# A change to a kernel

A Trainium2 kernel in raw Bass. Each change is traced through the code before it is run; then its result is given, and at the end why.

## The inputs

From the reference program:

~~~python
kernel_name = 'mk_adj_ffn_d1_adj_r2_c6b4ce'
_drawn_inputs = setup_inputs
def setup_inputs(seed: int=0):
    np.random.seed(seed)
    _w = jnp.asarray
    def _rec_inputs():
        import jax
        import jax.numpy as jnp
        _gk = jax.random.key(seed)
        x = -0.0002928 + 1 * jax.random.normal(jax.random.fold_in(_gk, 1), (32, 256, 128), jnp.float32)
        _a = jax.random.bernoulli(jax.random.fold_in(_gk, 2), 0.03125, (32, 256, 256))
        _a = jnp.logical_or(_a, jnp.swapaxes(_a, -1, -2))
        _a = jnp.logical_or(_a, jnp.eye(256, dtype=bool))
        _af = _a.astype(jnp.float32)
        adj = _af
        return (x, adj)
    x, adj = _rec_inputs()
    def _L0_gnn_setup():
        import jax, jax.numpy as jnp
        import numpy as np
        B, N, D_IN, D_OUT = (16, 512, 128, 128)
        NEG_INF = -9000000000000000.0
        LRELU_SLOPE = 0.2
        key = jax.random.key(seed)
        k1, k2, k3, k4 = jax.random.split(key, 4)
        x = jax.random.normal(k1, (B, N, D_IN), dtype=jnp.float32)
        adj_matrix = jax.random.randint(k2, (B, N, N), 0, 2).astype(jnp.float32)
        w_lim = float(np.sqrt(6.0 / (D_IN + D_OUT)))
        a_lim = float(np.sqrt(6.0 / (2 * D_OUT + 1)))
        W = jax.random.uniform(k3, (D_IN, D_OUT), minval=-w_lim, maxval=w_lim, dtype=jnp.float32)
        a = jax.random.uniform(k4, (2 * D_OUT, 1), minval=-a_lim, maxval=a_lim, dtype=jnp.float32)
        return {'x': x, 'adj_matrix': adj_matrix, 'W': W, 'a': a}
    _L0_gnn_all = _L0_gnn_setup()
    _L0_gnn_in = {k: v for k, v in _L0_gnn_all.items() if k in ('W', 'a')}
    del _L0_gnn_all
    def _L0_ffn_setup():
        import jax, jax.numpy as jnp
        import numpy as np
        TOP_K = 2
        key = jax.random.key(seed)
        ks = jax.random.split(key, 4)
        B, L, D, H, E = (8, 2048, 128, 512, 8)
        s = 0.02
        return {'x': jax.random.normal(ks[0], (B, L, D), jnp.float32), 'Wg': jax.random.normal(ks[1], (D, E), jnp.float32) * s, 'bg': jnp.zeros((E,), jnp.float32), 'W1': jax.random.normal(ks[2], (E, D, H), jnp.float32) * s, 'b1': jnp.zeros((E, H), jnp.float32), 'W2': jax.random.normal(ks[3], (E, H, D), jnp.float32) * s, 'b2': jnp.zeros((E, D), jnp.float32)}
    _L0_ffn_all = _L0_ffn_setup()
    _L0_ffn_in = {k: v for k, v in _L0_ffn_all.items() if k in ('Wg', 'bg', 'W1', 'b1', 'W2', 'b2')}
    del _L0_ffn_all
    return {'x': x, 'adj': adj, 'L0_gnn_W': _L0_gnn_in['W'], 'L0_gnn_a': _L0_gnn_in['a'], 'L0_ffn_Wg': _L0_ffn_in['Wg'], 'L0_ffn_bg': _L0_ffn_in['bg'], 'L0_ffn_W1': _L0_ffn_in['W1'], 'L0_ffn_b1': _L0_ffn_in['b1'], 'L0_ffn_W2': _L0_ffn_in['W2'], 'L0_ffn_b2': _L0_ffn_in['b2']}
def setup_inputs(seed=0):
    import zlib
    import numpy as np
    out = dict(_drawn_inputs(seed))
    spreads = {'L0_ffn_bg': (0.0, 0.1), 'L0_ffn_b1': (0.0, 0.494), 'L0_ffn_b2': (0.0, 0.1)}
    factors = {}
    for name, (base, spread) in spreads.items():
        noise = np.random.default_rng([zlib.crc32(name.encode()), seed]).standard_normal(out[name].shape)
        drawn = base * np.exp(spread * noise) if base else spread * noise
        out[name] = jnp.asarray(drawn.astype(out[name].dtype))
    for name, factor in factors.items():
        out[name] = (out[name] * factor).astype(out[name].dtype)
    return out
~~~

## The kernel

This version passes the check below. Parts that the changes do not touch are left out, as marked.

~~~python
from contextlib import ExitStack
import concourse.bass as bass
from concourse import mybir
F32 = mybir.dt.float32
F32R = mybir.dt.float32r
BF16 = mybir.dt.bfloat16
I32 = mybir.dt.int32
U32 = mybir.dt.uint32
ALU = mybir.AluOpType
ACT = mybir.ActivationFunctionType
AX = mybir.AxisListType
P = 128
G, N, D = 32, 256, 128
T = N // P
E, H, K = 8, 512, 2
C = H // P
TOK = G * N
TILES = TOK // P
ROW = D + 2
STRIDE = TOK + P
SLOTS = TOK * K // P + E
# ... lines 22 to 26 left out
EPS = 1e-5
RING = 8
CH = 8
# ... lines 30 to 39 stand in the diff
    w1_hi w2_hi w1_lo w2_lo
    cnt_ready over_ready ntile_ready ntri_ready cumend_ready comp_ready eid_ready span_ready
    spanmul_ready rowsum_ready tab_f tab_ready pads_done dummy_done
    xt_ps xt_hi xt_lo up_ps biased gelu_done gt_ps gt_hi gt_lo down_ps y_half y_full y_scaled
    first_add second_add stored passed_pool passed_dve
""".split()
def build(nc, x, adj, W, a, Wg, bg, W1, b1, W2, b2, out):
    xs = nc.dram_tensor("routed_rows", (XS_ROWS, ROW), F32, kind="Internal").ap()
    ytok = nc.dram_tensor("expert_out", (K * TOK, D), F32, kind="Internal").ap()
    x_tiles = x.rearrange("g (t p) d -> p (g t) d", p=P)
    out_tiles = out.rearrange("g (t p) d -> p (g t) d", p=P)
    adj_tiles = adj.rearrange("g (t p) j -> g p t j", p=P)
    y_tiles = ytok.rearrange("(k n p) d -> k p n d", k=K, p=P)
    with ExitStack() as ctx:
# ... lines 54 to 60 stand in the diff
        y_in = [ctx.enter_context(nc.semaphore(f"y_in{i}")) for i in range(4)]
        bank = [ctx.enter_context(nc.psum_tensor(f"bank{i}", [P, 512], F32)) for i in range(8)]
        X = sb("X", [P, TILES + 4, D])
# ... lines 64 to 66 left out
        iota_e = sb("iota_e", [P, E])
# ... lines 68 to 73 left out
        bg_rep = sb("bg_rep", [P, E])
# ... lines 75 to 77 left out
        W1hi = sb("W1hi", [P, E * H], F32R)
        W1lo = sb("W1lo", [P, E * H], F32R)
        W2hl = sb("W2hl", [P, E * C, 2, D], F32R)
# ... lines 81 to 89 stand in the diff
        dst_sb = sb("dst_sb", [P, 2, N])
        relu_sb = sb("relu_sb", [P, 2, T, N])
        mask = sb("mask", [P, 2, T, N])
        e_sb = sb("e_sb", [P, 2, T, N])
        emax = sb("emax", [P, 2, T])
        nmax = sb("nmax", [P, 2, T])
        p_sb = sb("p_sb", [P, 2, T, N])
# ... lines 97 to 105 stand in the diff
        top = sb("top", [P, 2, T, 8])
        topi = sb("topi", [P, 2, T, 8], U32)
        pick = sb("pick", [P, 2, T, K])
        gap = sb("gap", [P, 2, 4, T])
        hot = sb("hot", [P, 2, T, K, E])
        sel = sb("sel", [P, 2, T, E], BF16)
        pos = sb("pos", [P, 2, T, E])
        posm = sb("posm", [P, 2, T, K, E])
        slot = sb("slot", [P, 2, T, K], I32)
        base = sb("base", [P, E])
        base0 = sb("base0", [P, E])
        dest = sb("dest", [P, T, K])
        eps_t = sb("eps_t", [P, 1])
# ... lines 119 to 143 left out
        xt = part(RING, ROW)
        xTh = sb("xTh", [P, 2, P], F32R)
# ... lines 146 to 148 left out
        gTh = sb("gTh", [P, 2, H], F32R)
        gTl = sb("gTl", [P, 2, H], F32R)
        ya = part(2, D)
        yb = part(2, D)
        ys = part(RING, D)
# ... lines 154 to 156 left out
        def ready(eng, name, g):
            eng.wait_ge(s[name], g + 1)
        def freed(eng, name, g, depth=2):
            if not isinstance(g, int) or g >= depth:
                eng.wait_ge(s[name], g + 1 - depth)
        def alone(eng):
            eng.sem_inc(s["passed_pool" if eng is nc.gpsimd else "passed_dve"], 1)
        def steps_of(eng, start, count, unroll, lag, step):
            for i in range(start):
                step(i, i % unroll)
            with eng.Fori(start, count - unroll + 1, unroll) as i0:
                for j in range(unroll):
                    step(i0 + j, j)
            for i in range(count, count + lag):
# ... lines 171 to 186 stand in the diff
            sp.dma_start(Wg_sb[:], Wg).then_inc(s["weights_in"], 16)
            sp.dma_start(bg_rep[:], bg.rearrange("(o e) -> o e", o=1).to_broadcast([P, E])).then_inc(s["weights_in"], 16)
            load_graph(1, 1)
            sp.dma_start(W1s.rearrange("p (e h) -> p e h", e=E), W1.rearrange("e d h -> d e h")).then_inc(s["ffn_weights_in"], 16)
            sp.dma_start(W2s, W2.rearrange("e (c p) d -> p (e c) d", p=P)).then_inc(s["ffn_weights_in"], 16)
# ... lines 192 to 233 left out
        def _(pool):
# ... lines 235 to 257 left out
            pool.iota(row0[:], pattern=[[P, SLOTS]], base=0, channel_multiplier=0,
                      allow_small_or_imprecise_dtypes=True)
# ... lines 260 to 265 stand in the diff
                    for k in range(K):
                        pool.indirect_dma_start(xs, bass.IndirectOffsetOnAxis(ap=slot[:, b, t, k:k + 1], axis=0),
                                                rows[:, b, t, k, :], None).then_inc(rows_sent[b], 16)
            steps_of(pool, 2, G, 2, 0, send_rows)
            def send_tile(i, b):
                ready(pool, "y_scaled", i)
                alone(pool)
                pool.indirect_dma_start(ytok, bass.IndirectOffsetOnAxis(ap=xt[:, b, D + 1:D + 2].bitcast(I32), axis=0),
                                        ys[:, b, :], None, bounds_check=SKIP - 1, oob_is_err=False
                                        ).then_inc(tile_out[b], 16)
            steps_of(pool, RING, SLOTS, RING, 0, send_tile)
        @block.tensor
        def _(pe):
# ... lines 279 to 284 left out
            def transpose_xhat(g, b):
                ready(pe, "xhat_ready", g)
                freed(pe, "xhat_t_sb", g, 1)
                for t in range(T):
                    m = nc.tensor.transpose(bank[0][:, t * P:(t + 1) * P], xhat[:, b, t, :], ident[:])
                m.then_inc(s["xhat_t_ps"], 1)
            def project(g, b):
# ... lines 292 to 298 left out
                nc.tensor.matmul(bank[2][:, 0:N], wa2[:], xhatT[:, b, :], start=True, stop=True).then_inc(s["dst_ps"], 1)
            def transpose_p(g, b):
                ready(pe, "p_ready", g)
                freed(pe, "p_t_sb", g, 1)
                for j in range(T):
                    for t in range(T):
                        m = nc.tensor.transpose(bank[3][:, j * N + t * P:j * N + (t + 1) * P],
                                                p_sb[:, b, t, j * P:(j + 1) * P], ident[:])
                m.then_inc(s["p_t_ps"], 1)
            def attend(g, b):
                ready(pe, "p_t_sb", g)
                freed(pe, "x1_ready", g, 1)
                for t in range(T):
                    for j in range(T):
                        m = nc.tensor.matmul(bank[4][:, t * D:(t + 1) * D], pT[:, b, j, t * P:(t + 1) * P],
                                             h_sb[:, b, j, 0:D], start=(j == 0), stop=(j == T - 1))
                m.then_inc(s["attn_ps"], 1)
            def transpose_xn(g, b):
                ready(pe, "rows_ready", g)
                freed(pe, "xn_t_sb", g, 1)
                for t in range(T):
                    m = nc.tensor.transpose(bank[5][:, t * P:(t + 1) * P], rows[:, b, t, 0, 0:D], ident[:])
                m.then_inc(s["xn_t_ps"], 1)
            def gate(g, b):
                ready(pe, "xn_t_sb", g)
                freed(pe, "logits_sb", g, 1)
                for t in range(T):
                    m = nc.tensor.matmul(bank[6][:, t * E:(t + 1) * E], xnT[:, b, t * P:(t + 1) * P], Wg_sb[:],
                                         start=True, stop=True)
                m.then_inc(s["logits_ps"], 1)
            def count(g, b):
# ... lines 330 to 335 left out
                nc.tensor.matmul(c[:, 2 * E:3 * E], ones[:], sel[:, b, 0, :], start=True, stop=False)
                nc.tensor.matmul(c[:, 2 * E:3 * E], ones[:], sel[:, b, 1, :], start=False, stop=True
# ... lines 338 to 357 stand in the diff
            pe.wait_ge(s["w1_lo"], G)
            pe.wait_ge(s["w2_lo"], G)
            def turn_x(i, b, r):
                pe.wait_ge(tile_in[r], (i - r) * 2 + 16)
                freed(pe, "xt_lo", i)
                nc.tensor.transpose(bank[b][:, 0:P], xt[:, r, 0:D], ident[:]).then_inc(s["xt_ps"], 1)
# ... lines 364 to 371 left out
                nc.tensor.matmul(o[:], xTl[:, b, :], hi, start=False, stop=True).then_inc(s["up_ps"], 1)
# ... lines 373 to 392 left out
            def expert_step(i, j):
# ... lines 394 to 400 left out
                if on(i, 3, SLOTS):
                    down(i - 3, 1 - b)
# ... lines 403 to 415 stand in the diff
                nc.scalar.activation(h_sb[:, b, :, :].rearrange("p t d -> p (t d)"), bank[1][:, 0:T * (D + 2)],
                                     ACT.Copy).then_inc(s["h_sb"], 1)
                ready(act, "dst_ps", g)
                freed(act, "e_sum", g)
                nc.scalar.activation(dst_sb[:, b, :], bank[2][:, 0:N], ACT.Copy, scale=SLOPE).then_inc(s["dst_sb"], 1)
                ready(act, "h_sb", g)
                for t in range(T):
# ... lines 423 to 436 stand in the diff
                nc.scalar.activation(dst, src, ACT.Copy).then_inc(s[done], 1)
            def gate_exp(g, b):
                ready(act, "gap_ready", g)
                nc.scalar.activation(gap[:, b, 1, :], gap[:, b, 0, :], ACT.Exp).then_inc(s["gap_exp"], 1)
            def split_weights(g):
                if isinstance(g, int) and g == 0:
                    act.wait_ge(s["ffn_weights_in"], 64)
                nc.scalar.activation(W1hi[:, bass.ds(g * P, P)], W1s[:, bass.ds(g * P, P)], ACT.Copy
                                     ).then_inc(s["w1_hi"], 1)
                nc.scalar.activation(W2hl[:, bass.ds(g, 1), 0, :].rearrange("p o d -> p (o d)"),
                                     W2s[:, bass.ds(g, 1), :].rearrange("p o d -> p (o d)"), ACT.Copy
# ... lines 448 to 502 stand in the diff
            dve.tensor_copy(base[:], base0[:]).then_inc(s["base_init"], 1)
            dve.wait_ge(s["wa_ps"], 1)
            dve.tensor_scalar(Waug[:, D:D + 2], bank[1][:, 0:2], 1.0 - SLOPE, None, ALU.mult).then_inc(s["wrep_ready"], 1)
            dve.tensor_copy(Waug[:, 0:D], Wsb[:]).then_inc(s["wa_sb"], 1)
# ... lines 507 to 558 stand in the diff
                for t in range(T):
# ... lines 560 to 669 stand in the diff
            dve.tensor_copy(base_i[:], base[0:1, :]).then_inc(s["tab_f"], 1)
            dve.wait_ge(s["cnt_ready"], 1)
            dve.tensor_tensor(over[:], cnt[:].rearrange("o (e x) -> o e x", x=1).to_broadcast([1, E, TILES]),
# ... lines 673 to 695 left out
            dve.tensor_scalar(eid_i[:, 0:SLOTS], eid[:], float(E - 1), None, ALU.min).then_inc(s["tab_f"], 1)
            dve.wait_ge(s["rowsum_ready"], 1)
            dve.tensor_tensor(row_i[:, 0:SLOTS], rowsum[:], row0[:], ALU.add).then_inc(s["tab_f"], 1)
            dve.wait_ge(s["tab_f"], 3)
# ... lines 700 to 705 stand in the diff
                                      ).then_inc(s["xt_lo"], 1)
                if on(i, 1, SLOTS):
                    n, q = i - 1, 1 - b
                    e = dve.value_load(eid_i[0:1, bass.ds(n, 1)], min_val=0, max_val=E - 1)
                    ready(dve, "up_ps", n)
                    freed(dve, "gelu_done", n)
# ... lines 712 to 733 stand in the diff
                dve.wait_ge(y_in[c % 4], 32 * (c // 4 + 1))
                dve.tensor_tensor(xc, xc, ybuf[:, (c % 4) * 2, :], ALU.add).then_inc(s["first_add"], 1)
                dve.wait_ge(s["first_add"], c + 1)
                dve.tensor_tensor(xc, xc, ybuf[:, (c % 4) * 2 + 1, :], ALU.add).then_inc(s["second_add"], 1)
# ... lines 738 to 753 left out
~~~

## The check

Each version is built for the chip and then run in the instruction-level simulator with its race detector on. The run must end, and the outputs must be finite and agree with the reference within bounds. A version can fail by a data race, a semaphore race, a deadlock, NaN or inf, wrong values, a read of memory that it has not written, or a refusal by the build. The simulator fills memory that was never written with NaN and refuses most reads of bytes that still belong to an earlier tile. The race detector takes semaphore waits and drains, with what follows from them, as order. Queue order serves between TensorE's matmuls and transposes, except in the row-tile case below; on another engine it does not order a compute instruction's write after an earlier compute instruction's read, whatever the distance. It also counts as data races, when nothing orders them, two engines on one PSUM bank and 32-partition quadrant, reads included; two matmuls from different row tiles of one tiling mode into one bank and quadrant; and two Pool instructions in which different Q7 cores both read or both write the same 16 partitions, the cores being counted from each operand's start partition. A wait on an engine's compute instruction covers its earlier compute instructions. Most reads of SBUF or PSUM bytes last written under another tensor's name are refused, padding included.

## Change 1, to the kernel above

~~~diff
--- before.py
+++ after.py
@@ -30,10 +30,10 @@
 NCH = TILES // CH
 SEMAPHORES = """
     consts_made ident_zero weights_in ffn_weights_in wt_ps wt_sb wa_ps wa_sb wrep_ready
-    ln1_stats ln1_mv ln1_log ln1_root ln1_n1 ln1_n2 ln1_rstd xhat_ready
-    xhat_t_ps xhat_t_sb h_ps dst_ps h_sb dst_sb relu_sb
+    ln1_stats ln2_stats moments_ready log_ready root_ready newton1 newton2 rstd_ready
+    shift_ready xhat_ready xhat_t_ps xhat_t_sb h_ps dst_ps h_sb dst_sb relu_sb
     mask_ready e_sum e_max negmax_ready p_ready rinv_ready p_t_ps p_t_sb attn_ps
-    x1_ready ln2_stats ln2_mv ln2_log ln2_root ln2_n1 ln2_n2 ln2_rstd rows_ready
+    x1_ready rows_ready
     xn_t_ps xn_t_sb logits_ps logits_sb top_ready index_ready picks_ready gap_ready gap_exp
     gate_den gate_first gates_ready onehot_ready sel_ready count_ps pos_ready posmask_ready
     slots_ready base_ready dest_ready dest_moved base_init dest_init
@@ -54,7 +54,8 @@
         def sb(name, shape, dt=F32):
             return ctx.enter_context(nc.sbuf_tensor(name, shape, dt))
         s = {n: ctx.enter_context(nc.semaphore(n)) for n in SEMAPHORES}
-        graph_in = [ctx.enter_context(nc.semaphore(f"graph_in{i}")) for i in range(2)]
+        x_in = [ctx.enter_context(nc.semaphore(f"x_in{i}")) for i in range(2)]
+        adj_in = [ctx.enter_context(nc.semaphore(f"adj_in{i}")) for i in range(2)]
         rows_sent = [ctx.enter_context(nc.semaphore(f"rows_sent{i}")) for i in range(2)]
         tile_in = [ctx.enter_context(nc.semaphore(f"tile_in{i}")) for i in range(RING)]
         tile_out = [ctx.enter_context(nc.semaphore(f"tile_out{i}")) for i in range(RING)]
@@ -81,9 +82,10 @@
         W1s = Wstage[:, 0, :]
         W2s = Wstage[:, 1, :].rearrange("p (b d) -> p b d", d=D)
         adj_sb = sb("adj_sb", [P, 2, T, N])
-        st1 = sb("st1", [P, 2, T, 6])
-        mv1 = sb("mv1", [P, 2, T, 2])
-        rt1 = sb("rt1", [P, 2, 4, T])
+        stat = sb("stat", [P, 2, 2, T, 6])
+        mean_var = sb("mean_var", [P, 2, 2, T, 2])
+        root = sb("root", [P, 2, 4, 2, T])
+        shift = sb("shift", [P, 2, T])
         xhat = sb("xhat", [P, 2, T, D])
         xhatT = sb("xhatT", [P, 2, N])
         h_sb = sb("h_sb", [P, 2, T, D + 2])
@@ -97,9 +99,6 @@
         psums = sb("psums", [P, 2, T])
         rinv = sb("rinv", [P, 2, T])
         pT = sb("pT", [P, 2, T, N])
-        st2 = sb("st2", [P, 2, T, 6])
-        mv2 = sb("mv2", [P, 2, T, 2])
-        rt2 = sb("rt2", [P, 2, 4, T])
         rows = sb("rows", [P, 2, T, K, ROW])
         xnT = sb("xnT", [P, 2, N])
         lg = sb("lg", [P, 2, T, E])
@@ -171,16 +170,21 @@
                 step(i, i % unroll)
         def on(i, lag, count):
             return not isinstance(i, int) or 0 <= i - lag < count
-        LAST = 4
-        FIRST = 6
+        def norms(u):
+            if not isinstance(u, int):
+                return slice(0, 2)
+            return slice(0 if u < G else 1, 2 if u >= 3 else 1)
+        LAST = 5
+        FIRST = 8
         block = ctx.enter_context(nc.Block())
         @block.sync
         def _(sp):
             def load_graph(g, b):
+                freed(sp, "ln1_stats", g)
+                sp.dma_start(X[:, bass.ds(g * T, T), :], x_tiles[:, bass.ds(g * T, T), :]).then_inc(x_in[b], 16)
                 freed(sp, "mask_ready", g)
                 sp.dma_start(adj_sb[:, b, :, :], adj_tiles[bass.ds(g, 1)].rearrange("o p t j -> (o p) t j")
-                             ).then_inc(graph_in[b], 16)
-                sp.dma_start(X[:, bass.ds(g * T, T), :], x_tiles[:, bass.ds(g * T, T), :]).then_inc(graph_in[b], 16)
+                             ).then_inc(adj_in[b], 16)
             load_graph(0, 0)
             sp.dma_start(Wsb[:], W).then_inc(s["weights_in"], 16)
             sp.dma_start(a_sb[:], a.rearrange("(k o) x -> o (k x)", k=2), allow_slow_non_contiguous=True).then_inc(s["weights_in"], 16)
@@ -260,6 +264,25 @@
             pool.iota(dest[:], pattern=[[P, T], [TOK, K]], base=0, channel_multiplier=1,
                       allow_small_or_imprecise_dtypes=True).then_inc(s["consts_made"], 1)
             def send_rows(g, b):
+                if not isinstance(g, int) or g >= 2:
+                    pool.wait_ge(rows_sent[b], (g - b) * 32)
+                if not isinstance(g, int) or g >= 1:
+                    pool.wait_ge(s["dest_moved"], g)
+                alone(pool)
+                pool.tensor_copy(rows[:, b, :, :, D + 1].bitcast(I32), dest[:]).then_inc(s["dest_ready"], 1)
+                ready(pool, "w1_hi", g)
+                alone(pool)
+                pool.tensor_tensor(W1lo[:, bass.ds(g * P, P)], W1s[:, bass.ds(g * P, P)],
+                                   W1hi[:, bass.ds(g * P, P)].bitcast(F32), ALU.subtract).then_inc(s["w1_lo"], 1)
+                ready(pool, "w2_hi", g)
+                alone(pool)
+                pool.tensor_tensor(W2hl[:, bass.ds(g, 1), 1, :].rearrange("p o d -> p (o d)"),
+                                   W2s[:, bass.ds(g, 1), :].rearrange("p o d -> p (o d)"),
+                                   W2hl[:, bass.ds(g, 1), 0, :].rearrange("p o d -> p (o d)").bitcast(F32),
+                                   ALU.subtract).then_inc(s["w2_lo"], 1)
+                ready(pool, "dest_ready", g)
+                alone(pool)
+                pool.tensor_scalar(dest[:], dest[:], float(N), None, ALU.add).then_inc(s["dest_moved"], 1)
                 ready(pool, "slots_ready", g)
                 alone(pool)
                 for t in range(T):
@@ -338,20 +361,20 @@
                                  ).then_inc(s["count_ps"], 1)
             def first_layer(i, j):
                 b = j % 2
-                if on(i, 0, G):
-                    transpose_xhat(i, b)
+                if on(i, 3, G):
+                    transpose_p(i - 3, 1 - b)
                 if on(i, 4, G):
-                    count(i - 4, b)
-                if on(i, 2, G):
-                    transpose_p(i - 2, b)
+                    transpose_xn(i - 4, b)
+                if on(i, 1, G):
+                    transpose_xhat(i - 1, 1 - b)
+                if on(i, 5, G):
+                    count(i - 5, 1 - b)
                 if on(i, 3, G):
-                    transpose_xn(i - 3, 1 - b)
-                if on(i, 0, G):
-                    project(i, b)
-                if on(i, 3, G):
-                    gate(i - 3, 1 - b)
-                if on(i, 2, G):
-                    attend(i - 2, b)
+                    attend(i - 3, 1 - b)
+                if on(i, 4, G):
+                    gate(i - 4, b)
+                if on(i, 1, G):
+                    project(i - 1, 1 - b)
             steps_of(pe, FIRST, G, 2, LAST, first_layer)
             pe.wait_ge(s["tab_ready"], 1)
             pe.wait_ge(s["base_ready"], G)
@@ -403,13 +426,26 @@
             steps_of(pe, RING, SLOTS, RING, 3, expert_step)
         @block.scalar
         def _(act):
+            nc.scalar.preload_act_table_set("natural_log_exp_and_others")
             act.wait_ge(s["wt_ps"], 1)
             nc.scalar.activation(WT[:], bank[0][:, 0:P], ACT.Copy).then_inc(s["wt_sb"], 1)
-            def root(g, b, mv, rt, stats, log, done):
-                ready(act, stats, g)
-                nc.scalar.activation(rt[:, b, 0, :], mv[:, b, :, 1], ACT.Ln, bias=eps_t[:, 0:1]).then_inc(s[log], 1)
-                ready(act, log, g)
-                nc.scalar.activation(rt[:, b, 1, :], rt[:, b, 0, :], ACT.Exp, scale=-0.5).then_inc(s[done], 1)
+            def roots(u, b, step):
+                n = norms(u)
+                if step == 0:
+                    ready(act, "moments_ready", u)
+                    nc.scalar.activation(root[:, b, 0, n, :], mean_var[:, b, n, :, 1], ACT.Ln, bias=eps_t[:, 0:1]
+                                         ).then_inc(s["log_ready"], 1)
+                else:
+                    ready(act, "log_ready", u)
+                    nc.scalar.activation(root[:, b, 1, n, :], root[:, b, 0, n, :], ACT.Exp, scale=-0.5
+                                         ).then_inc(s["root_ready"], 1)
+            def norm1(g, b):
+                ready(act, "shift_ready", g)
+                freed(act, "xhat_t_ps", g)
+                for t in range(T):
+                    m = nc.scalar.activation(xhat[:, b, t, :], X[:, bass.ds(g * T + t, 1), :].rearrange("p o d -> p (o d)"),
+                                             ACT.Identity, bias=shift[:, b, t:t + 1], scale=root[:, b, 2, 0, t:t + 1])
+                m.then_inc(s["xhat_ready"], 1)
             def take_scores(g, b):
                 ready(act, "h_ps", g)
                 freed(act, "attn_ps", g)
@@ -423,14 +459,15 @@
                     m = nc.scalar.activation(relu_sb[:, b, t, :], bank[2][:, 0:N], ACT.Relu,
                                              bias=h_sb[:, b, t, D:D + 1], scale=1.0 - SLOPE)
                 m.then_inc(s["relu_sb"], 1)
-            def exps(g, b):
-                ready(act, "negmax_ready", g)
-                freed(act, "p_t_ps", g)
-                freed(act, "rinv_ready", g)
-                for t in range(T):
-                    m = nc.scalar.activation(p_sb[:, b, t, :], e_sb[:, b, t, :], ACT.Exp, bias=nmax[:, b, t:t + 1],
-                                             accum_out=psums[:, b, t:t + 1])
-                m.then_inc(s["p_ready"], 1)
+            def exps(g, b, t):
+                if t == 0:
+                    ready(act, "negmax_ready", g)
+                    freed(act, "p_t_ps", g)
+                    freed(act, "rinv_ready", g)
+                m = nc.scalar.activation(p_sb[:, b, t, :], e_sb[:, b, t, :], ACT.Exp, bias=nmax[:, b, t:t + 1],
+                                         accum_out=psums[:, b, t:t + 1])
+                if t == T - 1:
+                    m.then_inc(s["p_ready"], 1)
             def copy_out(g, b, ps, dst, src, done, user):
                 ready(act, ps, g)
                 freed(act, user, g)
@@ -448,55 +485,55 @@
                                      ).then_inc(s["w2_hi"], 1)
             def first_layer(i, j):
                 b = j % 2
+                if on(i, 1, G + 3):
+                    roots(i - 1, 1 - b, 0)
                 if on(i, 3, G):
-                    root(i - 3, 1 - b, mv2, rt2, "ln2_mv", "ln2_log", "ln2_root")
-                if on(i, 0, G):
-                    root(i, b, mv1, rt1, "ln1_mv", "ln1_log", "ln1_root")
+                    exps(i - 3, 1 - b, 0)
+                if on(i, 1, G + 3):
+                    roots(i - 1, 1 - b, 1)
+                if on(i, 3, G):
+                    exps(i - 3, 1 - b, 1)
                 if on(i, 2, G):
-                    exps(i - 2, b)
+                    take_scores(i - 2, b)
+                if on(i, 3, G):
+                    copy_out(i - 3, 1 - b, "p_t_ps", pT[:, 1 - b, :, :].rearrange("p j n -> p (j n)"), bank[3][:],
+                             "p_t_sb", "attn_ps")
+                if on(i, 5, G):
+                    gate_exp(i - 5, 1 - b)
                 if on(i, 1, G):
-                    take_scores(i - 1, 1 - b)
-                if on(i, 0, G):
-                    copy_out(i, b, "xhat_t_ps", xhatT[:, b, :], bank[0][:, 0:N], "xhat_t_sb", "dst_ps")
+                    norm1(i - 1, 1 - b)
                 if on(i, 4, G):
-                    gate_exp(i - 4, b)
-                if on(i, 2, G):
-                    copy_out(i - 2, b, "p_t_ps", pT[:, b, :, :].rearrange("p j n -> p (j n)"), bank[3][:],
-                             "p_t_sb", "attn_ps")
-                if on(i, 3, G):
-                    copy_out(i - 3, 1 - b, "xn_t_ps", xnT[:, 1 - b, :], bank[5][:, 0:N], "xn_t_sb", "logits_ps")
-                if on(i, 4, G):
-                    split_weights(i - 4)
+                    copy_out(i - 4, b, "xn_t_ps", xnT[:, b, :], bank[5][:, 0:N], "xn_t_sb", "logits_ps")
+                if on(i, 1, G):
+                    copy_out(i - 1, 1 - b, "xhat_t_ps", xhatT[:, 1 - b, :], bank[0][:, 0:N], "xhat_t_sb", "dst_ps")
+                if on(i, 5, G):
+                    split_weights(i - 5)
             steps_of(act, FIRST, G, 2, LAST, first_layer)
             def expert_step(i, j):
                 b = j % 2
-                if on(i, 4, SLOTS):
-                    n, r = i - 4, (j - 4) % RING
+                if on(i, 0, SLOTS):
+                    ready(act, "xt_ps", i)
+                    freed(act, "up_ps", i)
+                    nc.scalar.activation(xTh[:, b, :], bank[b][:, 0:P], ACT.Copy).then_inc(s["xt_hi"], 1)
+                if on(i, 5, SLOTS):
+                    n, r = i - 5, (j - 5) % RING
                     ready(act, "y_full", n)
                     if isinstance(i, int):
                         if n >= RING:
                             act.wait_ge(tile_out[r], n // RING * 16)
-                    elif j >= 4:
-                        act.wait_ge(tile_out[r], (i - j) * 2)
                     else:
-                        before_loop_round(i, j, r)
-                    nc.scalar.activation(ys[:, r, :], yb[:, b, :], ACT.Copy, scale=xt[:, r, D:D + 1]
+                        act.wait_ge(tile_out[r], (i - j) * 2 - (0 if j >= 5 else 16))
+                    nc.scalar.activation(ys[:, r, :], yb[:, 1 - b, :], ACT.Copy, scale=xt[:, r, D:D + 1]
                                          ).then_inc(s["y_scaled"], 1)
-                if on(i, 0, SLOTS):
-                    ready(act, "xt_ps", i)
-                    freed(act, "up_ps", i)
-                    nc.scalar.activation(xTh[:, b, :], bank[b][:, 0:P], ACT.Copy).then_inc(s["xt_hi"], 1)
+                if on(i, 2, SLOTS):
+                    ready(act, "gt_ps", i - 2)
+                    freed(act, "down_ps", i - 2)
+                    nc.scalar.activation(gTh[:, b, :], bank[4 + b][:], ACT.Copy).then_inc(s["gt_hi"], 1)
                 if on(i, 1, SLOTS):
                     ready(act, "biased", i - 1)
                     freed(act, "gt_ps", i - 1)
                     nc.scalar.activation(g_sb[:, 1 - b, :], hb[:, 1 - b, :], ACT.Gelu).then_inc(s["gelu_done"], 1)
-                if on(i, 2, SLOTS):
-                    ready(act, "gt_ps", i - 2)
-                    freed(act, "down_ps", i - 2)
-                    nc.scalar.activation(gTh[:, b, :], bank[4 + b][:], ACT.Copy).then_inc(s["gt_hi"], 1)
-            def before_loop_round(i, j, r):
-                act.wait_ge(tile_out[r], (i - j) * 2 - 16)
-            steps_of(act, 2 * RING, SLOTS, RING, 4, expert_step)
+            steps_of(act, 2 * RING, SLOTS, RING, 5, expert_step)
         @block.vector
         def _(dve):
             dve.wait_ge(s["consts_made"], 1)
@@ -507,52 +544,58 @@
             dve.tensor_copy(wa2[:], bank[1][:, 1:2].to_broadcast([P, P])).then_inc(s["wrep_ready"], 1)
             dve.wait_ge(s["wa_sb"], 1)
             dve.wait_ge(s["base_init"], 1)
-            def stats(g, b, src, st, mv, n_stats, n_mv):
-                for t in range(T):
-                    m = dve.bn_stats(st[:, b, t, :], src(t))
-                m.then_inc(s[n_stats], 1)
-                ready(dve, n_stats, g)
+            def xg(g, t):
+                return X[:, bass.ds(g * T + t, 1), :].rearrange("p o d -> p (o d)")
+            def stats(g, b, norm, done, t):
+                m = dve.bn_stats(stat[:, b, norm, t, :], xg(g, t))
+                if t == T - 1:
+                    m.then_inc(s[done], 1)
+            def moments(i, b):
+                n = norms(i)
+                if n.start == 0:
+                    ready(dve, "ln1_stats", i)
+                if n.stop == 2:
+                    ready(dve, "ln2_stats", i - 3)
                 alone(dve)
-                for t in range(T):
-                    m = dve.bn_aggr(mv[:, b, t, :], st[:, b, t, :])
-                m.then_inc(s[n_mv], 1)
-            def newton(g, b, mv, rt, name):
-                ready(dve, f"{name}_root", g)
-                ready(dve, f"{name}_mv", g)
-                dve.scalar_tensor_tensor(out=rt[:, b, 2, :], in0=mv[:, b, :, 1], scalar=EPS, in1=rt[:, b, 1, :],
-                                         op0=ALU.add, op1=ALU.mult).then_inc(s[f"{name}_n1"], 1)
-                ready(dve, f"{name}_n1", g)
-                dve.scalar_tensor_tensor(out=rt[:, b, 3, :], in0=rt[:, b, 2, :], scalar=-0.5, in1=rt[:, b, 1, :],
-                                         op0=ALU.mult, op1=ALU.mult).then_inc(s[f"{name}_n2"], 1)
-                ready(dve, f"{name}_n2", g)
-                dve.scalar_tensor_tensor(out=rt[:, b, 2, :], in0=rt[:, b, 3, :], scalar=1.5, in1=rt[:, b, 1, :],
-                                         op0=ALU.add, op1=ALU.mult).then_inc(s[f"{name}_rstd"], 1)
-                ready(dve, f"{name}_rstd", g)
-            def norm1(g, b):
-                newton(g, b, mv1, rt1, "ln1")
-                freed(dve, "xhat_t_ps", g)
-                for t in range(T):
-                    m = dve.tensor_scalar(xhat[:, b, t, :], X[:, bass.ds(g * T + t, 1), :].rearrange("p o d -> p (o d)"),
-                                          mv1[:, b, t, 0:1], rt1[:, b, 2, t:t + 1], ALU.subtract, ALU.mult)
-                m.then_inc(s["xhat_ready"], 1)
-            def norm2(g, b, r):
-                newton(g, b, mv2, rt2, "ln2")
-                if not isinstance(g, int) or g >= 2:
-                    dve.wait_ge(rows_sent[b], (g - r) * 32)
-                for t in range(T):
-                    m = dve.tensor_scalar(rows[:, b, t, :, 0:D],
-                                          X[:, bass.ds(g * T + t, 1), :].to_broadcast([P, K, D]),
-                                          mv2[:, b, t, 0:1], rt2[:, b, 2, t:t + 1], ALU.subtract, ALU.mult)
-                m.then_inc(s["rows_ready"], 1)
-            def scores(g, b):
+                for q in range(n.start, n.stop):
+                    for t in range(T):
+                        m = dve.bn_aggr(mean_var[:, b, q, t, :], stat[:, b, q, t, :])
+                m.then_inc(s["moments_ready"], 1)
+            def newton(u, b, step):
+                n = norms(u)
+                src, dst, num, op, done, wait = [
+                    (mean_var[:, b, n, :, 1], 2, EPS, ALU.add, "newton1", "root_ready"),
+                    (root[:, b, 2, n, :], 3, -0.5, ALU.mult, "newton2", "newton1"),
+                    (root[:, b, 3, n, :], 2, 1.5, ALU.add, "rstd_ready", "newton2")][step]
+                ready(dve, wait, u)
+                dve.scalar_tensor_tensor(out=root[:, b, dst, n, :], in0=src, scalar=num, in1=root[:, b, 1, n, :],
+                                         op0=op, op1=ALU.mult).then_inc(s[done], 1)
+            def make_shift(g, b):
+                ready(dve, "rstd_ready", g)
+                dve.scalar_tensor_tensor(out=shift[:, b, :], in0=mean_var[:, b, 0, :, 0], scalar=-1.0,
+                                         in1=root[:, b, 2, 0, :], op0=ALU.mult, op1=ALU.mult
+                                         ).then_inc(s["shift_ready"], 1)
+            def norm2(g, b, t, u):
+                if t == 0:
+                    ready(dve, "rstd_ready", g + 3)
+                    if not isinstance(g, int) or g >= 2:
+                        dve.wait_ge(rows_sent[b], (g - b) * 32)
+                m = dve.tensor_scalar(rows[:, b, t, :, 0:D], X[:, bass.ds(g * T + t, 1), :].to_broadcast([P, K, D]),
+                                      mean_var[:, u, 1, t, 0:1], root[:, u, 2, 1, t:t + 1], ALU.subtract, ALU.mult)
+                if t == T - 1:
+                    m.then_inc(s["rows_ready"], 1)
+            def make_mask(g, b):
+                dve.wait_ge(adj_in[b], (g - b) * 8 + 16)
                 freed(dve, "e_max", g)
                 dve.tensor_scalar(mask[:, b, :, :], adj_sb[:, b, :, :], 0.0, NEG, ALU.is_le, ALU.mult
                                   ).then_inc(s["mask_ready"], 1)
+            def sum_scores(g, b):
                 ready(dve, "relu_sb", g)
                 freed(dve, "p_ready", g)
-                for t in range(T):
-                    m = dve.tensor_tensor(e_sb[:, b, t, :], relu_sb[:, b, t, :], dst_sb[:, b, :], ALU.add)
-                m.then_inc(s["e_sum"], 1)
+                dve.tensor_tensor(e_sb[:, b, :, :], relu_sb[:, b, :, :],
+                                  dst_sb[:, b, :].rearrange("p (x n) -> p x n", x=1).to_broadcast([P, T, N]), ALU.add
+                                  ).then_inc(s["e_sum"], 1)
+            def mask_scores(g, b):
                 ready(dve, "e_sum", g)
                 ready(dve, "mask_ready", g)
                 alone(dve)
@@ -560,110 +603,154 @@
                     m = dve.tensor_tensor_reduce(e_sb[:, b, t, :], e_sb[:, b, t, :], mask[:, b, t, :], 1.0, -3.0e38,
                                                  ALU.add, ALU.max, emax[:, b, t:t + 1])
                 m.then_inc(s["e_max"], 1)
+            def negate_max(g, b):
                 ready(dve, "e_max", g)
                 dve.tensor_scalar(nmax[:, b, :], emax[:, b, :], -1.0, None, ALU.mult).then_inc(s["negmax_ready"], 1)
-            def residual(g, b):
+            def invert_sums(g, b):
                 ready(dve, "p_ready", g)
                 dve.reciprocal(rinv[:, b, :], psums[:, b, :]).then_inc(s["rinv_ready"], 1)
-                ready(dve, "rinv_ready", g)
-                ready(dve, "attn_ps", g)
-                for t in range(T):
-                    xg = X[:, bass.ds(g * T + t, 1), :].rearrange("p o d -> p (o d)")
-                    m = dve.scalar_tensor_tensor(out=xg, in0=bank[4][:, t * D:(t + 1) * D], scalar=rinv[:, b, t:t + 1],
-                                                 in1=xg, op0=ALU.mult, op1=ALU.add)
-                m.then_inc(s["x1_ready"], 1)
-                ready(dve, "x1_ready", g)
-                alone(dve)
-                stats(g, b, lambda t: X[:, bass.ds(g * T + t, 1), :].rearrange("p o d -> p (o d)"),
-                      st2, mv2, "ln2_stats", "ln2_mv")
-            def top_two(g, b):
+            def residual(g, b, t):
+                if t == 0:
+                    ready(dve, "rinv_ready", g)
+                    ready(dve, "attn_ps", g)
+                m = dve.scalar_tensor_tensor(out=xg(g, t), in0=bank[4][:, t * D:(t + 1) * D],
+                                             scalar=rinv[:, b, t:t + 1], in1=xg(g, t), op0=ALU.mult, op1=ALU.add)
+                if t == T - 1:
+                    m.then_inc(s["x1_ready"], 1)
+            def add_gate_bias(g, b):
                 ready(dve, "logits_ps", g)
-                for t in range(T):
-                    m = dve.tensor_tensor(lg[:, b, t, :], bank[6][:, t * E:(t + 1) * E], bg_rep[:], ALU.add)
-                m.then_inc(s["logits_sb"], 1)
+                dve.tensor_tensor(lg[:, b, :, :], bank[6][:, 0:T * E].rearrange("p (t e) -> p t e", t=T),
+                                  bg_rep[:].rearrange("p (x e) -> p x e", x=1).to_broadcast([P, T, E]), ALU.add
+                                  ).then_inc(s["logits_sb"], 1)
+            def top_values(g, b):
                 ready(dve, "logits_sb", g)
                 alone(dve)
                 for t in range(T):
                     m = dve.max(top[:, b, t, :], lg[:, b, t, :])
                 m.then_inc(s["top_ready"], 1)
+            def top_indices(g, b):
                 ready(dve, "top_ready", g)
                 alone(dve)
+                dve.tensor_tensor(gap[:, b, 0, :], top[:, b, :, 1], top[:, b, :, 0], ALU.subtract
+                                  ).then_inc(s["gap_ready"], 1)
                 for t in range(T):
                     m = dve.max_index(topi[:, b, t, :], top[:, b, t, :], lg[:, b, t, :])
                 m.then_inc(s["index_ready"], 1)
-                dve.tensor_tensor(gap[:, b, 0, :], top[:, b, :, 1], top[:, b, :, 0], ALU.subtract
-                                  ).then_inc(s["gap_ready"], 1)
+            def copy_picks(g, b):
                 ready(dve, "index_ready", g)
                 dve.tensor_copy(pick[:, b, :, :], topi[:, b, :, 0:K]).then_inc(s["picks_ready"], 1)
+            def one_hot(g, b):
+                ready(dve, "picks_ready", g)
+                dve.tensor_tensor(hot[:, b, :, :, :].rearrange("p t k e -> p (t k) e"),
+                                  iota_e[:].rearrange("p (x e) -> p x e", x=1).to_broadcast([P, T * K, E]),
+                                  pick[:, b, :, :].rearrange("p t (k x) -> p (t k) x", x=1).to_broadcast([P, T * K, E]),
+                                  ALU.is_equal).then_inc(s["onehot_ready"], 1)
             def select(g, b):
-                ready(dve, "picks_ready", g)
-                for t in range(T):
-                    for k in range(K):
-                        m = dve.tensor_scalar(hot[:, b, t, k, :], iota_e[:], pick[:, b, t, k:k + 1], None, ALU.is_equal)
-                m.then_inc(s["onehot_ready"], 1)
                 ready(dve, "onehot_ready", g)
                 freed(dve, "count_ps", g)
                 dve.tensor_tensor(sel[:, b, :, :], hot[:, b, :, 0, :], hot[:, b, :, 1, :], ALU.add
                                   ).then_inc(s["sel_ready"], 1)
-            def place(g, b):
-                ready(dve, "gap_exp", g)
-                dve.tensor_scalar(gap[:, b, 2, :], gap[:, b, 1, :], 1.0, None, ALU.add).then_inc(s["gate_den"], 1)
-                ready(dve, "gate_den", g)
-                dve.reciprocal(rows[:, b, :, 0, D], gap[:, b, 2, :]).then_inc(s["gate_first"], 1)
-                ready(dve, "gate_first", g)
-                dve.tensor_tensor(rows[:, b, :, 1, D], rows[:, b, :, 0, D], gap[:, b, 1, :], ALU.mult
-                                  ).then_inc(s["gates_ready"], 1)
-                dve.tensor_copy(rows[:, b, :, :, D + 1].bitcast(I32), dest[:]).then_inc(s["dest_ready"], 1)
-                ready(dve, "dest_ready", g)
-                dve.tensor_scalar(dest[:], dest[:], float(N), None, ALU.add).then_inc(s["dest_moved"], 1)
-                ready(dve, "count_ps", g)
-                if not isinstance(g, int) or g >= 1:
-                    dve.wait_ge(s["base_ready"], g)
-                for t in range(T):
-                    m = dve.tensor_tensor(pos[:, b, t, :], bank[7][:, t * E:(t + 1) * E], base[:], ALU.add)
-                m.then_inc(s["pos_ready"], 1)
-                ready(dve, "pos_ready", g)
-                dve.tensor_tensor(base[:], bank[7][:, 2 * E:3 * E], base[:], ALU.add).then_inc(s["base_ready"], 1)
-                for k in range(K):
-                    m = dve.tensor_tensor(posm[:, b, :, k, :], hot[:, b, :, k, :], pos[:, b, :, :], ALU.mult)
-                m.then_inc(s["posmask_ready"], 1)
-                ready(dve, "posmask_ready", g)
-                ready(dve, "gates_ready", g)
-                ready(dve, "dest_moved", g)
-                with nc.allow_low_precision(reason="a sum of one row number and zeros, all whole"):
-                    dve.tensor_reduce(slot[:, b, :, :], posm[:, b, :, :, :], AX.X, ALU.add).then_inc(s["slots_ready"], 1)
-            def split_weights(g):
-                ready(dve, "w1_hi", g)
-                dve.tensor_tensor(W1lo[:, bass.ds(g * P, P)], W1s[:, bass.ds(g * P, P)],
-                                  W1hi[:, bass.ds(g * P, P)].bitcast(F32), ALU.subtract).then_inc(s["w1_lo"], 1)
-                ready(dve, "w2_hi", g)
-                dve.tensor_tensor(W2hl[:, bass.ds(g, 1), 1, :].rearrange("p o d -> p (o d)"),
-                                  W2s[:, bass.ds(g, 1), :].rearrange("p o d -> p (o d)"),
-                                  W2hl[:, bass.ds(g, 1), 0, :].rearrange("p o d -> p (o d)").bitcast(F32),
-                                  ALU.subtract).then_inc(s["w2_lo"], 1)
+            def gates(g, b, step):
+                if step == 0:
+                    ready(dve, "gap_exp", g)
+                    dve.tensor_scalar(gap[:, b, 2, :], gap[:, b, 1, :], 1.0, None, ALU.add).then_inc(s["gate_den"], 1)
+                if step == 1:
+                    ready(dve, "gate_den", g)
+                    dve.reciprocal(rows[:, b, :, 0, D], gap[:, b, 2, :]).then_inc(s["gate_first"], 1)
+                if step == 2:
+                    ready(dve, "gate_first", g)
+                    dve.tensor_tensor(rows[:, b, :, 1, D], rows[:, b, :, 0, D], gap[:, b, 1, :], ALU.mult
+                                      ).then_inc(s["gates_ready"], 1)
+            def place(g, b, step):
+                if step == 0:
+                    ready(dve, "count_ps", g)
+                    if not isinstance(g, int) or g >= 1:
+                        dve.wait_ge(s["base_ready"], g)
+                    dve.tensor_tensor(pos[:, b, :, :], bank[7][:, 0:T * E].rearrange("p (t e) -> p t e", t=T),
+                                      base[:].rearrange("p (x e) -> p x e", x=1).to_broadcast([P, T, E]), ALU.add
+                                      ).then_inc(s["pos_ready"], 1)
+                if step == 1:
+                    ready(dve, "pos_ready", g)
+                    dve.tensor_tensor(base[:], bank[7][:, 2 * E:3 * E], base[:], ALU.add).then_inc(s["base_ready"], 1)
+                    for t in range(T):
+                        m = dve.tensor_tensor(posm[:, b, t, :, :], hot[:, b, t, :, :],
+                                              pos[:, b, t:t + 1, :].to_broadcast([P, K, E]), ALU.mult)
+                    m.then_inc(s["posmask_ready"], 1)
+                if step == 2:
+                    ready(dve, "posmask_ready", g)
+                    ready(dve, "gates_ready", g)
+                    if not isinstance(g, int) or g >= 2:
+                        dve.wait_ge(rows_sent[b], (g - b) * 32)
+                    with nc.allow_low_precision(reason="a sum of one row number and zeros, all whole"):
+                        dve.tensor_reduce(slot[:, b, :, :], posm[:, b, :, :, :], AX.X, ALU.add
+                                          ).then_inc(s["slots_ready"], 1)
             def first_layer(i, j):
                 b = j % 2
+                c = 1 - b
+                roots_on, norm_on, score_on = on(i, 1, G + 3), on(i, 1, G), on(i, 2, G)
+                sum_on, row_on, route_on = on(i, 3, G), on(i, 4, G), on(i, 5, G)
+                if roots_on:
+                    newton(i - 1, c, 0)
+                if score_on:
+                    make_mask(i - 2, b)
+                if roots_on:
+                    newton(i - 1, c, 1)
+                if route_on:
+                    add_gate_bias(i - 5, c)
+                if roots_on:
+                    newton(i - 1, c, 2)
+                if route_on:
+                    top_values(i - 5, c)
+                if norm_on:
+                    make_shift(i - 1, c)
+                if route_on:
+                    top_indices(i - 5, c)
+                if row_on:
+                    norm2(i - 4, b, 0, c)
+                if route_on:
+                    copy_picks(i - 5, c)
+                if row_on:
+                    norm2(i - 4, b, 1, c)
+                if route_on:
+                    one_hot(i - 5, c)
+                if score_on:
+                    sum_scores(i - 2, b)
+                if route_on:
+                    select(i - 5, c)
+                if score_on:
+                    mask_scores(i - 2, b)
+                if route_on:
+                    gates(i - 5, c, 0)
+                if sum_on:
+                    invert_sums(i - 3, c)
+                if route_on:
+                    gates(i - 5, c, 1)
+                if score_on:
+                    negate_max(i - 2, b)
+                if route_on:
+                    place(i - 5, c, 0)
+                if sum_on:
+                    residual(i - 3, c, 0)
+                if route_on:
+                    gates(i - 5, c, 2)
+                if sum_on:
+                    residual(i - 3, c, 1)
+                if route_on:
+                    place(i - 5, c, 1)
                 if on(i, 0, G):
-                    dve.wait_ge(graph_in[b], (i - b) * 16 + 32)
+                    dve.wait_ge(x_in[b], (i - b) * 8 + 16)
                     alone(dve)
-                    stats(i, b, lambda t: X[:, bass.ds(i * T + t, 1), :].rearrange("p o d -> p (o d)"),
-                          st1, mv1, "ln1_stats", "ln1_mv")
-                if on(i, 4, G):
-                    top_two(i - 4, b)
-                if on(i, 0, G):
-                    norm1(i, b)
-                if on(i, 4, G):
-                    select(i - 4, b)
-                if on(i, 3, G):
-                    norm2(i - 3, 1 - b, 1 - b)
-                if on(i, 1, G):
-                    scores(i - 1, 1 - b)
-                if on(i, 4, G):
-                    place(i - 4, b)
-                if on(i, 2, G):
-                    residual(i - 2, b)
-                if on(i, 4, G):
-                    split_weights(i - 4)
+                    stats(i, b, 0, "ln1_stats", 0)
+                    stats(i, b, 0, "ln1_stats", 1)
+                if route_on:
+                    place(i - 5, c, 2)
+                if sum_on:
+                    ready(dve, "x1_ready", i - 3)
+                    alone(dve)
+                    stats(i - 3, b, 1, "ln2_stats", 0)
+                    stats(i - 3, b, 1, "ln2_stats", 1)
+                if on(i, 0, G + 3):
+                    moments(i, b)
             steps_of(dve, FIRST, G, 2, LAST, first_layer)
             dve.wait_ge(s["base_ready"], G)
             dve.tensor_tensor(cnt[:], base[0:1, :], base0[0:1, :], ALU.subtract).then_inc(s["cnt_ready"], 1)
@@ -700,6 +787,10 @@
             dve.nop().then_inc(s["tab_ready"], 1)
             def expert_step(i, j):
                 b = j % 2
+                if on(i, 3, SLOTS):
+                    ready(dve, "gt_hi", i - 3)
+                    dve.tensor_tensor(gTl[:, 1 - b, :], bank[5 - b][:], gTh[:, 1 - b, :].bitcast(F32), ALU.subtract
+                                      ).then_inc(s["gt_lo"], 1)
                 if on(i, 0, SLOTS):
                     ready(dve, "xt_hi", i)
                     dve.tensor_tensor(xTl[:, b, :], bank[b][:, 0:P], xTh[:, b, :].bitcast(F32), ALU.subtract
@@ -712,22 +803,18 @@
                     dve.tensor_tensor(hb[:, q, :], bank[2 + q][:],
                                       b1_rep[:, bass.ds(e, 1), :].rearrange("p o h -> p (o h)"), ALU.add
                                       ).then_inc(s["biased"], 1)
-                if on(i, 2, SLOTS):
-                    ready(dve, "gt_hi", i - 2)
-                    dve.tensor_tensor(gTl[:, b, :], bank[4 + b][:], gTh[:, b, :].bitcast(F32), ALU.subtract
-                                      ).then_inc(s["gt_lo"], 1)
-                if on(i, 3, SLOTS):
-                    n, q = i - 3, 1 - b
+                if on(i, 4, SLOTS):
+                    n = i - 4
                     e = dve.value_load(eid_i[0:1, bass.ds(n, 1)], min_val=0, max_val=E - 1)
                     ready(dve, "down_ps", n)
-                    dve.tensor_tensor(ya[:, q, :], bank[6 + q][:, 0:D],
+                    dve.tensor_tensor(ya[:, b, :], bank[6 + b][:, 0:D],
                                       b2_rep[:, bass.ds(e, 1), :].rearrange("p o h -> p (o h)"), ALU.add
                                       ).then_inc(s["y_half"], 1)
                     ready(dve, "y_half", n)
                     freed(dve, "y_scaled", n)
-                    dve.tensor_tensor(yb[:, q, :], bank[6 + q][:, D:2 * D], ya[:, q, :], ALU.add
+                    dve.tensor_tensor(yb[:, b, :], bank[6 + b][:, D:2 * D], ya[:, b, :], ALU.add
                                       ).then_inc(s["y_full"], 1)
-            steps_of(dve, RING, SLOTS, RING, 3, expert_step)
+            steps_of(dve, RING, SLOTS, RING, 4, expert_step)
             ybuf = Wstage[:].rearrange("p k (c n) -> p (k c) n", c=4)
             for c in range(NCH):
                 xc = X[:, c * CH:(c + 1) * CH, :].rearrange("p n d -> p (n d)")
~~~

### Trace

1. The diff, hunk by hunk:
 - The semaphore list merges the ln1/ln2 chains into `moments_ready` … `rstd_ready` and adds `shift_ready`.
 - `graph_in` becomes `x_in` and `adj_in`.
 - The statistics buffers become `stat`, `mean_var` and `root`, with a norm axis, and `shift` is added.
 - `norms(u)` is added; LAST is 5, FIRST is 8.
 - `load_graph` loads X first, under `ln1_stats`.
 - Pool's `send_rows` takes over the `dest` copy into `rows`, the `dest` move, and the `W1lo`/`W2hl` subtractions.
 - PE's first layer is reordered and lagged by one.
 - ACT gains a table preload, `roots` and `norm1`, has `exps` split by t, and orders its expert step differently with y_scaled at lag 5.
 - DVE's first layer is cut into interleaved pieces, its expert step moves `gTl` to lag 3 and `ya`/`yb` to lag 4.

2. Loads. Each of `x_in[b]` and `adj_in[b]` gets 16 per graph. DVE waits `(i - b) * 8 + 16`: 16 at i=0, 32 at i=2, 256 at i=31, b=1, which is 16 graphs. Can a later load fill an earlier count? Load g waits `ln1_stats` >= g-1, so graph g-2 was already awaited; `mask_ready` does the same for adj. SP issues X(g) before it waits for mask g-2, which DVE makes in step g ahead of `stats(g)`, so there is no cycle.

3. `norms`. For ints 0..2 it gives slice(0,1), for 3..31 slice(0,2), for 32..34 slice(1,2). The register loop has i from 8 to 31, so u=i-1 is at least 7 and both norms are live. `moments` runs for u=0..34, `roots` and `newton` for i=1..35. The last `norm2`, g=31, runs at i=35 and waits `rstd_ready` for 34. Its `u` slot is c = 1-b, the parity of 34, and matches `stats(i - 3, b, 1, ...)` written at i=34.

4. Reuse of `root`, `mean_var`, `shift`. Does `newton(u,0)` overwrite row 2 while ACT's `norm1(u-2)` reads it as scale? DVE waits `root_ready(u)`, and ACT issued `norm1(u-2)` two steps earlier, so that wait covers it. ACT's Exp overwrites row 1, last read by DVE's newton of u-2; ACT has waited `moments_ready(u)`, a later DVE instruction. `mean_var` in slot u is read by `norm2` at i=u+1 and rewritten at i=u+2, after DVE's own wait on `ln1_stats` or `ln2_stats`. `shift` follows from `root_ready(g)` too. These hold.

5. X under `norm1` and `residual`. ACT reads X for xhat; DVE writes X only after `attn_ps`, which stands behind PE's transpose of that xhat. The order is carried by `xhat_ready` and its successors.

6. Cycles between engines, middle step i=12.
 - DVE needs root_ready(11): ACT step 12, fed by moments(11) in DVE step 11.
 - `place(7, c, 0)` needs count(7) in PE step 12, behind transpose_p(9), transpose_xn(8), transpose_xhat(11). exps(9) needs negmax from DVE step 11; norm2(8) and `make_shift(11)` precede on DVE, and `select(7)` precedes `place`.
 - `residual(9)` needs attend(9), PE step 12, after `p_t_sb(9)`.
 - ACT's `take_scores(10)` needs project(10), PE step 11.
 - Pool's send_rows(7) needs w1_hi(7) at the end of ACT step 12; `norm2(9)`, which needs rows_sent of 7, is in DVE step 13. ACT step 12 does not need DVE step 13. No cycle in the printed lines.

7. `rows_sent[b]` gets 64 per graph, T*K = 4 DMAs of 16. `(g - b) * 32` is 64 at g=2, 128 at g=4, and all three waiters (norm2, place step 2, Pool) wait before the next increments are issued. `slot` is protected before its rewrite. Column D+1 on Pool and columns 0:D and D on DVE are disjoint bytes.

8. Expert step. For n=i-5, ACT reads `yb[1-b]`, of n's parity; DVE writes `yb[b]` for n=i-4. In the loop i0=16, j=5: n=16, wait 32, two earlier rounds. j=0: n=11, wait 32-16=16, one earlier round. `down(i-3)` on PE needs gt_lo(i-3), now first in DVE step i, from gt_hi in ACT step i-1. `ya[b]` is overwritten after the y_half(n-1) wait, which covers the read at n-2. SLOTS is 136, a multiple of 8. Sound.

9. DVE operands. `e_sb` takes a broadcast `dst_sb` of [P,T,N]; `lg` and `pos` each have one PSUM input. The `hot` compare has both broadcasts in 3-D form. ACT Identity takes [P,1] scale and bias. All are legal by the printed forms.

10. Pool's new work. `W1lo` reads `W1s` after `ready(pool, "w1_hi", g)`, and ACT waited `ffn_weights_in` first; so that holds. `W2hl` is similar. The `dest` move waits `dest_ready(g)`, and the next copy waits `dest_moved` >= g. What orders the first copy, at g=0? Pool issues `pool.iota(dest[:], ...).then_inc(s["consts_made"], 1)`. Then `steps_of(pool, 2, G, 2, 0, send_rows)` calls send_rows(0,0). The `rows_sent` wait is skipped since g < 2, and the `dest_moved` wait since g < 1. `alone(pool)` is only a `sem_inc` on `passed_pool`, which no printed line awaits. Then `pool.tensor_copy(rows[..., D + 1].bitcast(I32), dest[:])` reads `dest`.

11. Is there another wait between them? The iota directly precedes the function definition, and the unrolled start of `steps_of` adds nothing; left-out Pool lines come before the iota and cannot cover it. In the old version DVE read `dest` behind `dve.wait_ge(s["consts_made"], 1)`; that wait stayed on DVE while the read moved to Pool. The first wait on Pool after the copy is `w1_hi`.

12. Does queue order serve? Only TensorE is granted it by the check. The Trainium skill's GPSIMD engine reference says completion gates only what waits on the semaphore and does not hold back the next Pool instruction. Each core reads the partitions it wrote itself here, so the cross-core staleness described there does not arise on the chip, yet the detector accepts waits and drains as order, and neither is present. The kernel waits on its own semaphores for same-engine read-after-write elsewhere, as in `ready(act, "h_sb", g)` and `ready(dve, "newton1", ...)`. The `sem_inc` is a sequencer action and signals no completion of the iota.

13. Weighing. Counts, parities and cross-engine waits close. The one unordered pair is Pool's iota write of `dest` against the copy that reads it at graph 0, present on every schedule and met early. The doubt left is whether the detector counts a same-queue read after a write on Pool. The forecast is a data race on `dest`.

Verdict before the run: it fails with a data race (chance of passing: 30 in 100).

### Result

The version failed with a data race.

~~~text
RaceCondition: Single-core race (core 0)
READ(dest) without proper synchronization with prior op WRITE(dest) which is Pool instruction #22, but this READ is only synchronized with Pool instructions through #12.
Prior Instruction I-597 :  PL Iota out=[dt.float32@dest_set:[[4, 128], [1, 4]]] pattern=[[128, 2], [8192, 2]] base=0 channel_multiplier=1  update:S[consts_made]++1
Current Instruction I-599 :  PL TensorCopy out=[dt.int32@rows_set+129:[[1040, 128], [130, 4]]] in=[dt.float32@dest_set:[[4, 128], [1, 4]]]  update:S[dest_ready]++1
~~~

## Trying a fix

Steps 10 and 13 found this: I-599, the copy into `rows`, reads `dest` after iota I-597, Pool #22, while Pool is synchronized only through #12. A repair can supply a Pool wait on `consts_made`; directly after the iota, it runs once and covers graph 0.

~~~diff
--- before.py
+++ after.py
@@ -264,4 +264,5 @@
             pool.iota(dest[:], pattern=[[P, T], [TOK, K]], base=0, channel_multiplier=1,
                       allow_small_or_imprecise_dtypes=True).then_inc(s["consts_made"], 1)
+            pool.wait_ge(s["consts_made"], 1)
             def send_rows(g, b):
                 if not isinstance(g, int) or g >= 2:
~~~

The copy for graph 0 now follows the completed iota, and later copies already wait for `dest_moved`. The count of 1 is the one that DVE waits for, and Pool raises it before waiting, so no cycle arises. If a left-out line also raised `consts_made`, the count could be too low; DVE's use speaks against that. A second race, hidden behind this early one, in the reordered steps remains the larger risk. Chance of passing: 85 in 100.

The patched version passed the check.

The run confirms that the missing Pool wait was the reported fault and that no second one hid behind it in the simulator; the patched version was not run on a chip. The patch cures the fault and adds no order beyond what the first copy needs, so it gives up nothing of the change. The same wait could stand in `send_rows` before the `dest` copy, limited to graph 0.

## Why change 1 failed

The deciding rule is that the detector takes waits and drains, with what follows from them, as order, and that Pool's queue order does not serve for a read that follows a write this closely. The first half is in the check's text; the message settles the second. Before the change the copy ran on DVE, behind `dve.wait_ge(s["consts_made"], 1)`. On a chip the cross-core staleness does not arise here, as step 12 argues; whether a core could read its own write too early is not settled by these runs.

The trace in hindsight. Steps 10 to 12 decided it and hold. Step 13's open doubt, whether the detector counts a same-queue read after a write on Pool, is settled for a read this close behind the write: it does. The recounts hold: 256 for `x_in` at i=31, 64 per graph on `rows_sent`, waits of 32 and 16 in the expert loop, 136 slots. The patched version adds one wait and passes, which agrees with steps 2 to 9 on the counts, parities and cross-engine waits, as far as the simulator shows.

To carry over. When a read moves to another engine, list the setup waits that protected it on the old engine and check the first trip, where the loop guards are skipped; the new engine needs order of its own, from a wait, a drain or what follows from them, even if it wrote the data itself just before.
